# A change to a kernel

A Trainium2 kernel in raw Bass. Each change is traced through the code before it is run; then its result is given, and at the end why.

## The inputs

From the reference program:

~~~python
kernel_name = 'mk_xattn_ffn_d4_seqx_r4_135bb7'
~~~

The reference program's inputs, by name, type and shape:

~~~text
x: float32 [16, 112, 256]
ctx_1024: float32 [16, 375, 256]
mask_BxSxS2_bk1: bool [16, 112, 375]
mask_Bx1xS2_ik0: int32 [16, 1, 375]
L0_xattn_Wk: float32 [256, 256]
L0_xattn_bk: float32 [256]
L0_xattn_Wq: float32 [256, 256]
L0_xattn_bq: float32 [256]
L0_xattn_Wc: float32 [256, 256]
L0_xattn_bc: float32 [256]
L0_ffn_Wr: float32 [256, 8]
L0_ffn_W1: float32 [8, 256, 1024]
L0_ffn_b1: float32 [8, 1024]
L0_ffn_W2: float32 [8, 1024, 256]
L0_ffn_b2: float32 [8, 256]
L1_xattn_Wq: float32 [256, 16, 64]
L1_xattn_Wk: float32 [256, 16, 64]
L1_xattn_Wv: float32 [256, 16, 64]
L1_xattn_Wo: float32 [16, 64, 256]
L1_xattn_proj: float32 [128, 64]
L1_ffn_w1: float32 [8, 256, 128]
L1_ffn_b1: float32 [8, 128]
L1_ffn_w2: float32 [8, 128, 256]
L1_ffn_b2: float32 [8, 256]
L1_ffn_centroids: float32 [8, 256]
L1_ffn_w_route: float32 [8, 256]
L2_xattn_Wq: float32 [256, 1024]
L2_xattn_Wk: float32 [256, 1024]
L2_xattn_Wv: float32 [256, 1024]
L2_xattn_Wo: float32 [1024, 256]
L2_xattn_bo: float32 [256]
L2_ffn_rw1: float32 [256, 256]
L2_ffn_rb1: float32 [256]
L2_ffn_rw2: float32 [256, 8]
L2_ffn_rb2: float32 [8]
L2_ffn_ew1: float32 [8, 256, 512]
L2_ffn_eb1: float32 [8, 512]
L2_ffn_ew2: float32 [8, 512, 256]
L2_ffn_eb2: float32 [8, 256]
L3_xattn_Wq: float32 [256, 256]
L3_xattn_bq: float32 [256]
L3_xattn_Wk: float32 [256, 256]
L3_xattn_bk: float32 [256]
L3_xattn_Wv: float32 [256, 256]
L3_xattn_bv: float32 [256]
L3_xattn_Wo: float32 [256, 256]
L3_xattn_bo: float32 [256]
L3_ffn_Wg: float32 [256, 8]
L3_ffn_bg: float32 [8]
L3_ffn_W1: float32 [8, 256, 256]
L3_ffn_b1: float32 [8, 256]
L3_ffn_W2: float32 [8, 256, 256]
L3_ffn_b2: float32 [8, 256]
~~~

## The kernel

This version passes the check below. Parts that the changes do not touch are left out, as marked.

~~~python
from contextlib import ExitStack
import numpy as np
import concourse.bass as bass
from concourse import mybir
F32 = mybir.dt.float32
F16 = mybir.dt.float16
U32 = mybir.dt.uint32
ALU = mybir.AluOpType
ACT = mybir.ActivationFunctionType
AX = mybir.AxisListType
B, S, D = 16, 112, 256
SK, KT, KP = 375, 3, 125
DC = D // 128
H = 16
# ... lines 15 to 19 left out
NT = 21
LN_EPS = 1e-5
HI, LO = 0, 1
PARTS = ((LO, HI), (HI, LO), (HI, HI))
WS = 64.0
BIG = 1e30
class Mem:
    def __init__(self, nc, stack, tag):
        self.nc, self.stack, self.tag = nc, stack, tag
# ... lines 29 to 34 left out
    def sb(self, name, shape, dt=F32):
        return self.stack.enter_context(self.nc.sbuf_tensor(f"{self.tag}_{name}", shape, dt))
    def bank(self, name):
        return self.stack.enter_context(self.nc.psum_tensor(f"{self.tag}_{name}", [128, 512], F32))
    def sem(self, name):
        self.sems.append(self.nc.alloc_semaphore(f"{self.tag}_{name}"))
        return self.sems[-1]
# ... lines 42 to 52 left out
            def _(dve):
                dve.memset(zero[:, :], 0.0).then_inc(zeroed, 1)
            @block.sync
            def _(sp):
                sp.dma_start(X[:, :, :], x.rearrange("b s d -> s b d")).then_inc(x_in, 16)
                sp.wait_ge(x_in, 16)
                sp.wait_ge(zeroed, 1)
                for i in range(xg.shape[0] // 128 // ZR):
                    sp.dma_start(xg.rearrange("(i p j) d -> i p (j d)", p=128, j=ZR)[i], zero[:, :]).then_inc(cleared, 16)
            @block.gpsimd
            def _(pool):
                pool.memset(ident[:, :], 0.0).then_inc(blank, 1)
                pool.wait_ge(blank, 1)
                pool.affine_select(out=ident[:, :], in_=ident[:, :], compare_op=ALU.not_equal, fill=1.0,
                                   base=0, pattern=[[-1, 128]], channel_multiplier=1).then_inc(made, 1)
                pool.iota(iota8[:, :], pattern=[[1, E]], base=0, channel_multiplier=0,
                          allow_small_or_imprecise_dtypes=True).then_inc(made, 1)
def layernorm_phase(nc, tag, X, XT, ident, xn=None, fetch=None, prepare=None):
    HB = B // 2
    with ExitStack() as st:
# ... lines 73 to 82 left out
        xn_done, turned, evacuated, eps_done = (m.sem(n) for n in ("xn", "turned", "evac", "eps"))
        with nc.Block() as block:
            if fetch is not None:
                @block.sync
                def _(sp):
                    fetch(sp)
            if prepare is not None:
                @block.gpsimd
                def _(pool):
                    prepare(pool)
# ... lines 93 to 129 left out
            def _(pe):
                for g in range(G):
                    for c in range(DC):
                        for t in range(GT):
                            if c == 0:
                                pe.wait_ge(xn_done, g * GT + t + 1)
                            mm = pe.transpose(banks[g * DC + c][:, t * S:(t + 1) * S],
# ... lines 137 to 143 stand in the diff
    HB = 128 // step
    NB = H // HB
    VW = H * hd
    VN = min(VW, 512)
    kv = [("q", c, 0) for c in range(C)] + [("k", c, 0) for c in range(C)]
# ... lines 149 to 157 stand in the diff
        wk = m.sb("wk", [128, DC, H * hd])
        wv = m.sb("wv", [128, DC, VW]) if Wv is not None else None
        wo = m.sb("wo", [128, NB, D])
        bqT = m.sb("bqT", [128, C]) if bq is not None else None
        bkT = m.sb("bkT", [128, C]) if bk is not None else None
# ... lines 163 to 189 stand in the diff
            m.sem(n) for n in ("turned", "PT_done", "av", "y", "out", "x_done"))
        pool_waited, dve_waited, biased = m.sem("pool_waited"), m.sem("dve_waited"), m.sem("biased")
        half = NB // 2
        n_weights = 4 + (Wv is not None) + (bq is not None) + (bk is not None) + (bv is not None)
        if hd == 16:
# ... lines 195 to 208 stand in the diff
                if not (isinstance(b, int) and b < 2):
                    sp.wait_ge(av_done, H * (b - 1))
                sp.dma_start(v[:, u, :, :], ctx[b].rearrange("(j p) d -> p j d", p=KP)).then_inc(v_in[u], 16)
# ... lines 212 to 214 left out
        def fetch(sp):
# ... lines 216 to 229 left out
            if bk is not None:
                sp.dma_start(bkT[:, :], bk).then_inc(weights_in, 16)
            if bv is not None:
                sp.dma_start(bv_bc[:, :], bv.unsqueeze(0).to_broadcast([128, VW])).then_inc(weights_in, 16)
# ... lines 234 to 251 stand in the diff
        p_bank = [m.bank("p0"), m.bank("p1")]
# ... lines 253 to 294 stand in the diff
            @block.scalar
            def _(act):
                def evacuate(b, u, n):
# ... lines 298 to 318 stand in the diff
                        act.wait_ge(turned, H * b + h - 3)
# ... lines 320 to 322 left out
                def take_y(b, u, hf):
                    act.wait_ge(av_done, H * b + 8 * hf + 8)
                    if not (first(b) or (isinstance(b, int) and b == 1)) and hf == 0:
                        act.wait_ge(out_done, b - 1)
                    act.copy(yT[:, u, hf * half:(hf + 1) * half, :],
# ... lines 328 to 351 stand in the diff
                take_y(B - 1, 1, 1)
            @block.vector
            def _(dve):
                def make_mask(b, u):
                    dve.wait_ge(mask_in[u], 16 * (b // 2) + 16 if isinstance(b, int) else (b - u) * 8 + 16)
                    if mask_kind == "per_query":
                        dve.tensor_scalar(mask_add[:, u, :], mask_raw[:, u, :], BIG, None, ALU.mult).then_inc(mask_made, 1)
                    else:
                        dve.tensor_scalar(mask_add[:, u, :], mask_raw[:, u, :], 0, BIG, ALU.is_equal,
                                          ALU.mult).then_inc(mask_made, 1)
# ... lines 362 to 367 stand in the diff
                    dve.wait_ge(scored, H * b + h + 1)
# ... lines 369 to 392 left out
                def body(b, u):
# ... lines 394 to 416 stand in the diff
                    if kv[n][0] == "v" and bv is not None:
# ... lines 418 to 426 left out
            def _(pe):
                def project(b, u, n):
                    kind, c, w = kv[n]
                    out = p_bank[n % 2]
                    if n == 0:
                        pe.wait_ge(kc_in[u], 16 * (b // 2) + 16 if isinstance(b, int) else (b - u) * 8 + 16)
                        if not first(b):
                            pe.wait_ge(evacuated, NP * b)
                        if not first(b) and not (isinstance(b, int) and b == 1):
                            pe.wait_ge(x_done, b)
                    elif kind == "v" and bv is not None and kv[n - 1][0] == "k":
# ... lines 438 to 443 stand in the diff
                                           XT[:, i, bass.ds(b * S, S)], start=i == 0, stop=i == DC - 1)
# ... lines 445 to 447 left out
                        else:
                            mm = pe.matmul(out[0:KP, 0:VN], kc[:, u, i, c * KP:(c + 1) * KP],
                                           wv[:, i, w * VN:(w + 1) * VN], start=i == 0, stop=i == DC - 1)
# ... lines 451 to 463 stand in the diff
                        pe.wait_ge(PT_done, H * b + h - 1)
                    for j in range(KT):
                        mm = pe.transpose(t_bank[h % 2][0:KP, j * S:(j + 1) * S],
                                          P[:, h % 4, j * KP:(j + 1) * KP], ident[0:S, 0:S])
# ... lines 468 to 473 stand in the diff
                        pe.wait_ge(y_done, 2 * b - 1 + h // 8)
# ... lines 475 to 489 left out
                def body(b, u):
                    for h in range(H):
                        if h < H - 3:
# ... lines 493 to 514 stand in the diff
                weigh(B - 1, 1, H - 1)
                out_product(B - 1, 1)
def linear_attention_phase(nc, tag, X, XT, ident, ctxT, WqT, WkT, projT, Wv, Wo):
    DH, M, EPS = 64, 128, 1e-3
    RATIO = 1.0 / float(np.sqrt(M))
    NPAIR = H // 2
    KN = H * M // 512
    VN = H * DH // 512
    VC = DH + 1
    units = [("k", j, n) for j in range(KT) for n in range(KN)] + \
            [("v", j, n) for j in range(KT) for n in range(VN)] + [("q", g, 0) for g in range(H // 4)]
    NU, NK, NV = len(units), KT * KN, KT * VN
    with ExitStack() as st:
# ... lines 528 to 534 stand in the diff
        kc16 = m.sb("kc16", [128, 2, 2, DC, SK], F16)
        kvs = m.sb("kvs", [128, H, VC])
        rden = m.sb("rden", [128, 4 * S])
# ... lines 538 to 543 stand in the diff
        kc_in = [m.sem("kc_in0"), m.sem("kc_in1")]
        ones_made, unit_done, k_evac, v_evac, q_evac = (
            m.sem(n) for n in ("ones", "unit", "k_evac", "v_evac", "q_evac"))
        kvs_done, kvs_evac, nd_done, rden_done, att_done, out_done, x_done = (
            m.sem(n) for n in ("kvs_done", "kvs_evac", "nd", "rden", "att", "out", "x_done"))
        with ExitStack() as st2:
# ... lines 550 to 565 left out
            u_bank = [m.bank(f"u{i}") for i in range(4)]
# ... lines 567 to 572 stand in the diff
                    pe.wait_ge(proj_in, 32)
                    n = 0
                    for w in range(2):
                        for pr in range(NPAIR):
# ... lines 577 to 596 stand in the diff
                    act.wait_ge(fold_evac, n + 1)
# ... lines 598 to 611 stand in the diff
        kp16 = m.sb("kp16", [KP, 2, KT, H * M], F16)
# ... lines 613 to 620 left out
        first = lambda b: isinstance(b, int) and b == 0
        last = lambda b: isinstance(b, int) and b == B - 1
        with nc.Block() as block:
            @block.sync
            def _(sp):
                def body(b, u):
                    sp.wait_ge(kc_split, b - 1)
                    sp.dma_start(kc[:, u, :, :], ctxT[b].rearrange("(c p) s -> p c s", p=128)).then_inc(kc_in[u], 16)
                with sp.Fori(1, B // 2) as i:
                    body(i * 2, 0)
                    body(i * 2 + 1, 1)
# ... lines 632 to 635 left out
                def low(b, u):
                    pool.wait_ge(kc_hi, b + 1)
                    pool.tensor_tensor(kc16[:, u, LO, :, :], kc[:, u, :, :], kc16[:, u, HI, :, :],
                                       ALU.subtract).then_inc(kc_split, 1)
# ... lines 640 to 645 left out
                def body(b, u):
                    for n in range(NK):
                        feature_low(b, u, n)
                    if not last(b):
                        low(b + 1, 1 - u)
# ... lines 651 to 654 left out
                def high(b, u):
                    act.wait_ge(kc_in[u], 16 * (b // 2) + 16 if isinstance(b, int) else (b - u) * 8 + 16)
                    if not (isinstance(b, int) and b < 2):
                        act.wait_ge(unit_done, NU * (b - 2) + NK + NV)
                    act.copy(kc16[:, u, HI, :, :], kc[:, u, :, :]).then_inc(kc_hi, 1)
# ... lines 660 to 681 left out
            def _(dve):
# ... lines 683 to 699 left out
                def body(b, u):
# ... lines 701 to 707 left out
                    for n in range(NK, NK + NV):
                        _, j, w = units[n]
                        dve.wait_ge(v_evac, NV * b + n - NK + 1)
                        dve.scalar_tensor_tensor(v16[:, LO, j, w * 8:(w + 1) * 8, 0:DH],
                                                 u_bank[(u * NU + n) % 4][0:KP, 0:512].rearrange("p (h d) -> p h d", d=DH),
                                                 1.0 / WS, v16[:, HI, j, w * 8:(w + 1) * 8, 0:DH], ALU.mult,
                                                 ALU.subtract).then_inc(v_low, 1)
                    if not first(b):
# ... lines 716 to 722 stand in the diff
# ... lines 723 to 725 left out
            def _(pe):
# ... lines 727 to 736 left out
                def unit(b, u, n):
# ... lines 738 to 742 left out
                    out = u_bank[(u * NU + n) % 4]
# ... lines 744 to 752 stand in the diff
                        for a, z in PARTS:
# ... lines 754 to 797 left out
                def body(b, u):
# ... lines 799 to 808 left out
                    for n in range(NK + NV, NU):
                        unit(b, u, n)
# ... lines 811 to 817 stand in the diff
                num_den(B - 1, 1, 1)
                out_product(B - 1)
def router_phase(nc, tag, X, XT, gates, ident, iota8, kind, b2, Wr=None, bias=None, cent=None,
                 rw1=None, rb1=None, hots=None, weights=None, xn=None, add_xn=False):
# ... lines 822 to 836 left out
        weights_in, added, logits_done, link, exp_done, sub_done, gates_done = (
            m.sem(n) for n in ("weights_in", "added", "logits", "link", "exp", "sub", "gates"))
# ... lines 839 to 877 left out
                def _(pool):
                    for t in range(B):
                        pool.tensor_tensor(X[:, t, :], X[:, t, :], xn[:, t, :], ALU.add).then_inc(added, 1)
# ... lines 881 to 1084 left out
                def body(i):
                    for s in range(SG):
                        hidden(i, s)
                        if s > 0:
                            output(i, s - 1)
                        elif not peeled(i):
                            output_prev(i)
# ... lines 1092 to 1137 left out
        before = m.sb("before", [S, S])
# ... lines 1139 to 1177 left out
            def _(pe):
                pe.wait_ge(made, 4)
                pe.wait_ge(hot_done, 1)
                pe.matmul(prefix_bank[0:S, 0:B * E], before[:, :], hot[:, :, :].rearrange("s b e -> s (b e)"),
                          start=True, stop=True).then_inc(counted, 1)
                pe.matmul(total_bank[0:S, 0:B * E], ones[:, :], hot[:, :, :].rearrange("s b e -> s (b e)"),
                          start=True, stop=True).then_inc(counted, 1)
# ... lines 1185 to 1264 left out
            def _(pool):
                with pool.Fori(0, TURNS) as i:
                    for s in range(R):
                        pool.wait_ge(y_done, (i * R + s + 1) * MT)
                        pool.dma_start(yg_t[:, bass.ds((i * R + s) * MT, MT), :], y[:, s, :, :]).then_inc(stored[s], 16)
                for s in range(R):
                    pool.wait_ge(stored[s], 16 * TURNS)
# ... lines 1272 to 1348 left out
def combine_phase(nc, tag, X, yg, slots, weights):
    K = len(slots)
# ... lines 1351 to 1357 left out
            def _(pool):
                for n in range(K * B):
                    k, b = divmod(n, B)
                    pool.indirect_dma_start(
                        out=got[:, n, :], out_offset=None, in_=yg[:, :],
                        in_offset=bass.IndirectOffsetOnAxis(ap=slots[k][:, b:b + 1], axis=0)).then_inc(fetched[n % 8], 16)
                    if n >= 7:
                        pool.wait_ge(fetched[(n - 7) % 8], 16 * ((n - 7) // 8 + 1))
            @block.vector
            def _(dve):
                for n in range(K * B):
                    k, b = divmod(n, B)
                    dve.wait_ge(fetched[n % 8], 16 * (n // 8 + 1))
                    if k > 0:
                        dve.wait_ge(x_done, (k - 1) * B + b + 1)
                    dve.scalar_tensor_tensor(out=X[:, b, :], in0=got[:, n, :], scalar=weights[k][:, b:b + 1],
                                             in1=X[:, b, :], op0=ALU.mult, op1=ALU.add).then_inc(x_done, 1)
                dve.wait_ge(x_done, K * B)
# ... lines 1376 to 1381 left out
            def _(sp):
                sp.dma_start(out.rearrange("b s d -> s b d"), X[:, :, :]).then_inc(stored, 16)
                sp.wait_ge(stored, 16)
                sp.wait_ge(cleared, 16 * (NT * 256 // 128 // ZR))
def build(nc, a, out, stop=8):
    with ExitStack() as st:
        m = Mem(nc, st, "all")
        X = m.sb("X", [S, B, D])
        XT = m.sb("XT", [128, DC, B * S])
# ... lines 1391 to 1393 left out
        xg = nc.dram_tensor("rows", (NT * 256, D), F32, kind="Internal").ap()
# ... lines 1395 to 1400 stand in the diff
                m2 = Mem(nc, st2, f"s{t}")
# ... lines 1402 to 1412 left out
                experts_phase(nc, f"f{t}", rows, rows_out, tile_expert, ident, W1, b1, W2, F, func, TS)
# ... lines 1414 to 1420 stand in the diff
        def sub2():
            linear_attention_phase(nc, "a2", X, XT, ident, a["ctxT"], a["L1_WqT"], a["L1_WkT"], a["L1_projT"],
                                   a["L1_Wv"], a["L1_Wo"])
        def sub3():
            router_phase(nc, "r3", X, XT, gates, ident, iota8, "cos", a["L1_ffn_b2"], Wr=a["L1_wrT"],
                         cent=a["L1_ffn_centroids"])
# ... lines 1427 to 1433 stand in the diff
                       a["L2_ffn_rw2"], bias=a["L2_ffn_rb2"], add_xn=True, rw1=a["L2_ffn_rw1"], rb1=a["L2_rb1"])
# ... lines 1435 to 1441 stand in the diff
        first_sub, stop = stop if isinstance(stop, tuple) else (0, stop)
# ... lines 1443 to 1478 left out
~~~

## The check

Each version is built for the chip and then run in the instruction-level simulator with its race detector on. The run must end, and the outputs must be finite and agree with the reference within bounds. A version can fail by a data race, a semaphore race, a deadlock, NaN or inf, wrong values, a read of memory that it has not written, or a refusal by the build. The simulator fills memory that was never written with NaN and refuses most reads of bytes that still belong to an earlier tile. The race detector takes semaphore waits and drains, with what follows from them, as order. Queue order serves between TensorE's matmuls and transposes, except in the row-tile case below; on another engine it does not order a compute instruction's write after an earlier compute instruction's read, whatever the distance. It also counts as data races, when nothing orders them, two engines on one PSUM bank and 32-partition quadrant, reads included; two matmuls from different row tiles of one tiling mode into one bank and quadrant; and two Pool instructions in which different Q7 cores both read or both write the same 16 partitions, the cores being counted from each operand's start partition. A wait on an engine's compute instruction covers its earlier compute instructions. Most reads of SBUF or PSUM bytes last written under another tensor's name are refused, padding included.

## Change 1, to the kernel above

~~~diff
--- before.py
+++ after.py
@@ -137,7 +137,7 @@
                                               xn[:, g * GT + t, c * 128:(c + 1) * 128], ident[0:S, 0:S])
                         mm.then_inc(turned, 1)
 def attention_phase(nc, tag, X, XT, ident, ctxT, Wq, Wk, Wo, bo, bq=None, bk=None, Wv=None, bv=None,
-                    ctx=None, hd=16, mask=None, mask_kind=None):
+                    ctx=None, scratch=None, hd=16, mask=None, mask_kind=None):
     C = H * hd // 128
     HC = H // C
     step = 32 if hd == 16 else 64
@@ -149,9 +149,18 @@
     if Wv is not None:
         kv += [("v", j, n) for j in range(KT) for n in range(VW // VN)]
     NP = len(kv)
-    per_step = -(-NP // 11)
     scale = -float(hd) ** -0.5
-    NQ = C
+    QK = 2 * C
+    if hd == 16:
+        NPASS, KH = 1, H // 2
+        q_slots = [(0, 64 * r + 16 * i, r, 2, (HI, LO, HI)[i]) for r in range(2) for i in range(3)]
+        k_slots = [(0, 64 * r + 16 * i, r, 2, (HI, HI, LO)[i]) for r in range(2) for i in range(3)]
+    else:
+        NPASS, KH = 2, H
+        q_slots = [(n, 64 * i, 0, 1, (HI, LO)[n]) for n in range(2) for i in range(2)]
+        k_slots = [(0, 64 * i, 0, 1, (HI, LO)[i]) for i in range(2)]
+    NSLOT = len(q_slots) + len(k_slots)
+    split = hd == 64
     with ExitStack() as st:
         m = Mem(nc, st, tag)
         wq = m.sb("wq", [128, DC, H * hd])
@@ -163,27 +172,30 @@
         bv_bc = m.sb("bv_bc", [128, VW]) if bv is not None else None
         bo_bc = m.sb("bo_bc", [S, D])
         kc = m.sb("kc", [128, 2, DC, SK])
-        q_raw = m.sb("q_raw", [128, 2, C, S]) if hd == 16 else None
-        head_of = m.sb("head_of", [128, HC]) if hd == 16 else None
-        q = m.sb("q", [128, 2, H, S])
-        k = m.sb("k", [128, 2, C, SK])
+        if split:
+            kc16 = m.sb("kc16", [128, 2, 2, DC, SK], F16)
+            wk16 = m.sb("wk16", [128, 2, DC, H * hd], F16)
+            wv16 = m.sb("wv16", [128, 2, DC, VW], F16)
+        q = m.sb("q", [128, 2, NPASS, H, S], F16)
+        k = m.sb("k", [128, 2, KH, SK], F16)
+        q_dram, k_dram = scratch
         v = m.sb("v", [KP, 2, KT, VW])
         least = m.sb("least", [S, 2, H])
         total = m.sb("total", [S, 2, H])
         inv = m.sb("inv", [S, 2, H])
-        P = m.sb("P", [S, 4, SK])
-        PT = m.sb("PT", [KP, 2, KT, S])
-        yT = m.sb("yT", [128, 2, NB, S])
         if mask is not None:
             mask_raw = m.sb("mask_raw", [S, 2, SK], mask.dtype)
             mask_add = m.sb("mask_add", [S, 2, SK])
             masked = m.sb("masked", [S, 2, SK])
-        weights_in, zeroed, heads_made = m.sem("weights_in"), m.sem("zeroed"), m.sem("heads_made")
+        weights_in, zeroed = m.sem("weights_in"), m.sem("zeroed")
+        stack_in = [m.sem("stack_in0"), m.sem("stack_in1")]
+        parts_made, parts_out, bias_scaled = (m.sem(n) for n in ("parts_made", "parts_out", "bias_scaled"))
         kc_in = [m.sem("kc_in0"), m.sem("kc_in1")]
         v_in = [m.sem("v_in0"), m.sem("v_in1")]
         mask_in = [m.sem("mask_in0"), m.sem("mask_in1")]
         mask_made = m.sem("mask_made")
-        projected, evacuated, q_made = m.sem("projected"), m.sem("evacuated"), m.sem("q_made")
+        w_hi, w_split, kc_hi, kc_split = (m.sem(n) for n in ("w_hi", "w_split", "kc_hi", "kc_split"))
+        projected, evacuated = m.sem("projected"), m.sem("evacuated")
         scored, least_done, exp_done, inv_done, P_done = (
             m.sem(n) for n in ("scored", "least", "exp", "inv", "P_done"))
         turned, PT_done, av_done, y_done, out_done, x_done = (
@@ -195,14 +207,23 @@
             n_weights += 3
         def bodies(eng, body):
             body(0, 0)
-            with eng.Fori(0, (B - 2) // 2) as i:
+            with eng.Fori(0, (B - 4) // 2) as i:
                 body(i * 2 + 1, 1)
                 body(i * 2 + 2, 0)
-            body(B - 1, 1)
+            for b in range(B - 3, B):
+                body(b, b % 2)
         first = lambda b: isinstance(b, int) and b == 0
         last = lambda b: isinstance(b, int) and b == B - 1
-        def units(h):
-            return range(h * per_step, min((h + 1) * per_step, NP)) if h < 12 else ()
+        PER = 2 if hd == 64 else 1
+        QK_STEP, OUT_STEP = (H - QK // PER, 6) if hd == 64 else (10, 6)
+        def units(b, h):
+            n = QK + h - 1
+            if QK <= n < NP and not last(b):
+                return [(b + 1, n)]
+            n = PER * (h - QK_STEP)
+            if 0 <= n < QK and not (isinstance(b, int) and b >= B - 2):
+                return [(b + 2, n + i) for i in range(PER)]
+            return []
         def load(sp, b, u):
             sp.dma_start(kc[:, u, :, :], ctxT[b].rearrange("(c p) s -> p c s", p=128)).then_inc(kc_in[u], 16)
             if ctx is not None:
@@ -234,18 +255,17 @@
             load(sp, 0, 0)
             load(sp, 1, 1)
         def prepare(pool):
-            pool.memset(q[:, :, :, :], 0.0).then_inc(zeroed, 1) if hd == 64 else \
+            if hd == 16:
                 pool.memset(wo[:, :, :], 0.0).then_inc(zeroed, 1)
-            if hd == 16:
-                pool.memset(head_of[:, :], scale).then_inc(heads_made, 1)
-                pool.wait_ge(heads_made, 1)
-                pool.affine_select(out=head_of[:, :], in_=head_of[:, :], compare_op=ALU.is_ge, fill=0.0,
-                                   base=0, pattern=[[-hd, HC]], channel_multiplier=1).then_inc(heads_made, 1)
-                pool.wait_ge(heads_made, 2)
-                pool.affine_select(out=head_of[:, :], in_=head_of[:, :], compare_op=ALU.is_ge, fill=0.0,
-                                   base=hd - 1, pattern=[[hd, HC]], channel_multiplier=-1).then_inc(heads_made, 1)
-                pool.wait_ge(heads_made, 3)
+                pool.memset(q[:, :, :, :, :], 0.0).then_inc(zeroed, 1)
+                pool.memset(k[:, :, :, :], 0.0).then_inc(zeroed, 1)
         layernorm_phase(nc, tag + "n", X, XT, ident, fetch=fetch, prepare=prepare)
+        P = m.sb("P", [S, 4, SK])
+        PT = m.sb("PT", [KP, 2, KT, S])
+        yT = m.sb("yT", [128, 2, NB, S])
+        raw = m.sb("raw", [128, 2, SK])
+        q_parts = m.sb("q_parts", [128, 2, C, S], F16)
+        k_parts = m.sb("k_parts", [128, 2, C, SK], F16)
         s_bank = [m.bank("s0"), m.bank("s1")]
         t_bank = [m.bank("t0"), m.bank("t1")]
         y_bank = [m.bank("y0"), m.bank("y1")]
@@ -253,42 +273,89 @@
         with nc.Block() as block:
             @block.sync
             def _(sp):
+                def stack(b, u):
+                    if not (isinstance(b, int) and b < 2):
+                        sp.wait_ge(stack_in[u], 16 * NSLOT * (b // 2) if isinstance(b, int) else (b - u) * (8 * NSLOT))
+                    sp.wait_ge(parts_made, QK * (b + 1))
+                    rows = lambda d: d[u].rearrange("n (c p) s -> p n c s", p=128)
+                    for part in range(2):
+                        sp.dma_start(rows(q_dram)[:, part], q_parts[:, part, :, :]).then_inc(parts_out, 16)
+                        sp.dma_start(rows(k_dram)[:, part], k_parts[:, part, :, :]).then_inc(parts_out, 16)
+                    sp.wait_ge(parts_out, (b + 1) * 64)
+                    if not (isinstance(b, int) and b < 2):
+                        sp.wait_ge(scored, H * (b - 1))
+                    elif hd == 16:
+                        sp.wait_ge(zeroed, 3)
+                    for dram, out, slots in ((q_dram, q, q_slots), (k_dram, k, k_slots)):
+                        heads = dram[u].rearrange("n (h d) s -> n d h s", d=hd)
+                        for n, p0, h0, by, part in slots:
+                            if out is q:
+                                dst = q[p0:p0 + hd, u, n, h0::by, :]
+                            else:
+                                dst = k[p0:p0 + hd, u, :, :]
+                            sp.dma_start(dst, heads[part][:, h0::by, :]).then_inc(stack_in[u], 16)
                 def body(b, u):
-                    sp.wait_ge(projected, NP * (b - 1))
+                    stack(b - 1, 1 - u)
+                    if split:
+                        sp.wait_ge(kc_split, b - 1)
+                    else:
+                        sp.wait_ge(projected, NP * (b - 1))
                     if mask is not None:
                         sp.wait_ge(mask_made, b - 1)
                     load(sp, b, u)
-                with sp.Fori(1, B // 2) as i:
+                stack(0, 0)
+                body(2, 0)
+                body(3, 1)
+                with sp.Fori(2, B // 2) as i:
                     body(i * 2, 0)
                     body(i * 2 + 1, 1)
+                stack(B - 1, 1)
             @block.gpsimd
             def _(pool):
-                def spread_q(b, u, c):
-                    pool.wait_ge(evacuated, NP * b + c + 1)
-                    pool.tensor_tensor(q[:, u, c * HC:(c + 1) * HC, :],
-                                       q_raw[:, u, c, :].unsqueeze(1).to_broadcast([128, HC, S]),
-                                       head_of[:, :].unsqueeze(2).to_broadcast([128, HC, S]),
-                                       ALU.mult).then_inc(q_made, 1)
+                def part(b, n):
+                    kind, c, _ = kv[n]
+                    width, parts = (S, q_parts) if kind == "q" else (SK, k_parts)
+                    pool.wait_ge(evacuated, NP * b + n + 1)
+                    pool.tensor_tensor(parts[:, LO, c, :], raw[:, n % 2, 0:width], parts[:, HI, c, :],
+                                       ALU.subtract).then_inc(parts_made, 1)
                 def scale_P(b, u, h):
                     pool.wait_ge(inv_done, H * b + h + 1)
                     pool.sem_inc(pool_waited, 1)
                     pool.tensor_scalar(P[:, h % 4, :], P[:, h % 4, :], inv[:, u, h:h + 1], 1.0,
                                        ALU.mult, ALU.mult).then_inc(P_done, 1)
+                def low(b, u):
+                    pool.wait_ge(kc_hi, b + 1)
+                    pool.tensor_tensor(kc16[:, u, LO, :, :], kc[:, u, :, :], kc16[:, u, HI, :, :],
+                                       ALU.subtract).then_inc(kc_split, 1)
                 def body(b, u):
                     for h in range(H):
+                        if h == QK_STEP - 2 and split and not (isinstance(b, int) and b >= B - 2):
+                            low(b + 2, u)
                         if h == 12:
                             pool.tensor_tensor(X[:, b, :], X[:, b, :], bo_bc[:, :], ALU.add).then_inc(biased, 1)
-                        for n in units(h):
-                            if hd == 16 and kv[n][0] == "q" and not last(b):
-                                spread_q(b + 1, 1 - u, kv[n][1])
                         if h < H - 2:
                             scale_P(b, u, h + 2)
                         elif not last(b):
                             scale_P(b + 1, 1 - u, h + 2 - H)
+                        if h > 0:
+                            for b2, n in units(b, h - 1):
+                                if n < QK:
+                                    part(b2, n)
+                        elif not first(b):
+                            for b2, n in units(b - 1, H - 1):
+                                if n < QK:
+                                    part(b2, n)
                 pool.wait_ge(weights_in, 16 * n_weights)
-                if hd == 16:
-                    for c in range(C):
-                        spread_q(0, 0, c)
+                if split:
+                    low(0, 0)
+                if bq is not None:
+                    pool.tensor_scalar(bqT[:, :], bqT[:, :], scale, None, ALU.mult).then_inc(bias_scaled, 1)
+                for n in range(QK):
+                    part(0, n)
+                if split:
+                    low(1, 1)
+                for n in range(QK):
+                    part(1, n)
                 scale_P(0, 0, 0)
                 scale_P(0, 0, 1)
                 bodies(pool, body)
@@ -298,21 +365,29 @@
                     kind, c, w = kv[n]
                     act.wait_ge(projected, NP * b + n + 1)
                     src = p_bank[n % 2]
-                    if kind == "q" and hd == 16:
-                        if not first(b):
-                            act.wait_ge(q_made, NQ * b)
-                        act.activation(q_raw[:, u, c, :], src[:, 0:S], ACT.Identity,
-                                       bias=bqT[:, c:c + 1]).then_inc(evacuated, 1)
-                    elif kind == "q":
-                        act.mul(q[0:64, u, 2 * c, :], src[0:64, 0:S], scale)
-                        act.mul(q[64:128, u, 2 * c + 1, :], src[64:128, 0:S], scale).then_inc(evacuated, 1)
-                    elif kind == "k" and bk is not None:
-                        act.activation(k[:, u, c, :], src[:, 0:SK], ACT.Identity,
-                                       bias=bkT[:, c:c + 1]).then_inc(evacuated, 1)
-                    elif kind == "k":
-                        act.copy(k[:, u, c, :], src[:, 0:SK]).then_inc(evacuated, 1)
+                    if kind != "v":
+                        if not (first(b) and n < 2):
+                            act.wait_ge(parts_made, QK * b + n - 1)
+                        width, by = (S, scale) if kind == "q" else (SK, 1.0 / WS if split else 1.0)
+                        bias = bqT if kind == "q" else bkT
+                        if n == 0 and not first(b):
+                            act.wait_ge(parts_out, b * 64)
+                        parts = q_parts if kind == "q" else k_parts
+                        for dst in (parts[:, HI, c, :], raw[:, n % 2, 0:width]):
+                            if bias is not None:
+                                mv = act.activation(dst, src[:, 0:width], ACT.Identity, bias=bias[:, c:c + 1], scale=by)
+                            else:
+                                mv = act.mul(dst, src[:, 0:width], by)
+                        mv.then_inc(evacuated, 1)
                     elif bv is None:
-                        act.copy(v[:, u, c, w * VN:(w + 1) * VN], src[0:KP, 0:VN]).then_inc(evacuated, 1)
+                        if not (isinstance(b, int) and b < 2):
+                            act.wait_ge(av_done, H * (b - 1))
+                        act.mul(v[:, u, c, w * VN:(w + 1) * VN], src[0:KP, 0:VN], 1.0 / WS).then_inc(evacuated, 1)
+                def high(b, u):
+                    act.wait_ge(kc_in[u], 16 * (b // 2) + 16 if isinstance(b, int) else (b - u) * 8 + 16)
+                    if not (isinstance(b, int) and b < 2):
+                        act.wait_ge(projected, NP * (b - 1))
+                    act.copy(kc16[:, u, HI, :, :], kc[:, u, :, :]).then_inc(kc_hi, 1)
                 def exp(b, u, h):
                     act.wait_ge(least_done, H * b + h + 1)
                     if not (first(b) and h < 4):
@@ -328,24 +403,33 @@
                              y_bank[hf][:, 0:half * S].rearrange("p (n s) -> p n s", n=half)).then_inc(y_done, 1)
                 def body(b, u):
                     for h in range(H):
+                        if h == QK_STEP - 2 and split and not (isinstance(b, int) and b >= B - 2):
+                            high(b + 2, u)
                         if h < H - 3:
                             exp(b, u, h + 3)
                         elif not last(b):
                             exp(b + 1, 1 - u, h + 3 - H)
-                        if not last(b):
-                            for n in units(h):
-                                if not (kv[n][0] == "v" and bv is not None):
-                                    evacuate(b + 1, 1 - u, n)
+                        for b2, n in units(b, h):
+                            if not (kv[n][0] == "v" and bv is not None):
+                                evacuate(b2, 1 - u if n >= QK else u, n)
                         if h == 1 and not first(b):
                             take_y(b - 1, 1 - u, 1)
                         if h == 9:
                             take_y(b, u, 0)
-                if hd == 64:
-                    act.wait_ge(zeroed, 1)
+                if bq is not None:
+                    act.wait_ge(bias_scaled, 1)
                 act.wait_ge(weights_in, 16 * n_weights)
+                if split:
+                    high(0, 0)
+                    act.mul(wk16[:, HI, :, :], wk[:, :, :], WS).then_inc(w_hi, 1)
+                    act.mul(wv16[:, HI, :, :], wv[:, :, :], WS).then_inc(w_hi, 1)
                 for n in range(NP):
                     if not (kv[n][0] == "v" and bv is not None):
                         evacuate(0, 0, n)
+                if split:
+                    high(1, 1)
+                for n in range(QK):
+                    evacuate(1, 1, n)
                 for h in range(3):
                     exp(0, 0, h)
                 bodies(act, body)
@@ -362,6 +446,8 @@
                 def value_bias(b, u, n):
                     _, j, w = kv[n]
                     dve.wait_ge(projected, NP * b + n + 1)
+                    if not (isinstance(b, int) and b < 2):
+                        dve.wait_ge(av_done, H * (b - 1))
                     dve.tensor_tensor(v[:, u, j, w * VN:(w + 1) * VN], p_bank[n % 2][0:KP, 0:VN],
                                       bv_bc[0:KP, w * VN:(w + 1) * VN], ALU.add).then_inc(evacuated, 1)
                 def least_of(b, u, h):
@@ -394,23 +480,28 @@
                     for h in range(H):
                         if mask is not None and h == 2 and not last(b):
                             make_mask(b + 1, 1 - u)
+                        if h < H - 3:
+                            least_of(b, u, h + 3)
+                        elif not last(b):
+                            least_of(b + 1, 1 - u, h + 3 - H)
                         if h < H - 2:
                             invert(b, u, h + 2)
                         elif not last(b):
                             invert(b + 1, 1 - u, h + 2 - H)
-                        if h < H - 3:
-                            least_of(b, u, h + 3)
-                        elif not last(b):
-                            least_of(b + 1, 1 - u, h + 3 - H)
-                        if not last(b):
-                            for n in units(h):
-                                if kv[n][0] == "v" and bv is not None:
-                                    value_bias(b + 1, 1 - u, n)
+                        for b2, n in units(b, h):
+                            if kv[n][0] == "v" and bv is not None:
+                                value_bias(b2, 1 - u, n)
                         take_PT(b, u, h)
-                        if h == 13 and not first(b):
+                        if h == OUT_STEP + 1 and not first(b):
                             add_out(b - 1, 1 - u)
                 dve.memset(y_bank[0][:, :], 0.0).then_inc(x_done, 1)
                 dve.memset(y_bank[1][:, :], 0.0).then_inc(x_done, 1)
+                if split:
+                    dve.wait_ge(weights_in, 16 * n_weights)
+                    for n, (w, w16) in enumerate(((wk, wk16), (wv, wv16))):
+                        dve.wait_ge(w_hi, n + 1)
+                        dve.scalar_tensor_tensor(w16[:, LO, :, :], w[:, :, :], WS, w16[:, HI, :, :], ALU.mult,
+                                                 ALU.subtract).then_inc(w_split, 1)
                 if mask is not None:
                     make_mask(0, 0)
                 for n in range(NP):
@@ -438,6 +529,22 @@
                         pe.wait_ge(evacuated, NP * b + n)
                     elif n >= 2:
                         pe.wait_ge(evacuated, NP * b + n - 1)
+                    if split and kind != "q":
+                        pe.wait_ge(w_split, 1 + (kind == "v"))
+                        pe.wait_ge(kc_split, b + 1)
+                        n_mm = 0
+                        for x, z in PARTS:
+                            for i in range(DC):
+                                flags = dict(start=n_mm == 0, stop=n_mm == len(PARTS) * DC - 1)
+                                if kind == "k":
+                                    mm = pe.matmul(out[:, 0:SK], wk16[:, z, i, c * 128:(c + 1) * 128],
+                                                   kc16[:, u, x, i, :], **flags)
+                                else:
+                                    mm = pe.matmul(out[0:KP, 0:VN], kc16[:, u, x, i, c * KP:(c + 1) * KP],
+                                                   wv16[:, z, i, w * VN:(w + 1) * VN], **flags)
+                                n_mm += 1
+                        mm.then_inc(projected, 1)
+                        return
                     for i in range(DC):
                         if kind == "q":
                             mm = pe.matmul(out[:, 0:S], wq[:, i, c * 128:(c + 1) * 128],
@@ -451,13 +558,13 @@
                     mm.then_inc(projected, 1)
                 def score(b, u, h):
                     if h == 0:
-                        pe.wait_ge(evacuated, NP * (b + 1))
-                        if hd == 16:
-                            pe.wait_ge(q_made, NQ * (b + 1))
+                        pe.wait_ge(stack_in[u], 16 * NSLOT * (b // 2 + 1) if isinstance(b, int) else (b - u + 2) * (8 * NSLOT))
                     if not (first(b) and h < 2):
                         pe.wait_ge(exp_done if mask is None else least_done, H * b + h - 1)
-                    pe.matmul(s_bank[h % 2][0:S, 0:SK], q[:, u, h, :], k[:, u, h // HC, :],
-                              start=True, stop=True).then_inc(scored, 1)
+                    for n in range(NPASS):
+                        mm = pe.matmul(s_bank[h % 2][0:S, 0:SK], q[:, u, NPASS - 1 - n, h, :], k[:, u, h * KH // H, :],
+                                       start=n == 0, stop=n == NPASS - 1)
+                    mm.then_inc(scored, 1)
                 def turn(b, u, h):
                     pe.wait_ge(P_done, H * b + h + 1)
                     if not (first(b) and h < 2):
@@ -468,6 +575,8 @@
                     mm.then_inc(turned, 1)
                 def weigh(b, u, h):
                     pe.wait_ge(PT_done, H * b + h + 1)
+                    if h == 0:
+                        pe.wait_ge(evacuated, NP * (b + 1))
                     if h == 0 and ctx is not None:
                         pe.wait_ge(v_in[u], 16 * (b // 2) + 16 if isinstance(b, int) else (b - u) * 8 + 16)
                     if h % 8 == 0 and not first(b):
@@ -493,22 +602,24 @@
                             score(b, u, h + 3)
                         elif not last(b):
                             score(b + 1, 1 - u, h + 3 - H)
-                        todo = list(units(h)) if not last(b) else []
+                        todo = [(b2, 1 - u if n >= QK else u, n) for b2, n in units(b, h)]
                         if todo:
-                            project(b + 1, 1 - u, todo.pop(0))
+                            project(*todo.pop(0))
                         turn(b, u, h)
                         if h > 0:
                             weigh(b, u, h - 1)
                         elif not first(b):
                             weigh(b - 1, 1 - u, H - 1)
-                        for n in todo:
-                            project(b + 1, 1 - u, n)
-                        if h == 13 and not first(b):
+                        for unit in todo:
+                            project(*unit)
+                        if h == OUT_STEP and not first(b):
                             out_product(b - 1, 1 - u)
                 pe.wait_ge(weights_in, 16 * n_weights)
                 pe.wait_ge(x_done, 2)
                 for n in range(NP):
                     project(0, 0, n)
+                for n in range(QK):
+                    project(1, 1, n)
                 for h in range(3):
                     score(0, 0, h)
                 bodies(pe, body)
@@ -528,7 +639,8 @@
         m = Mem(nc, st, tag)
         wkf = m.sb("wkf", [128, 2, DC, H * M], F16)
         wv16 = m.sb("wv16", [128, 2, DC, H * DH], F16)
-        wqf = m.sb("wqf", [128, DC, H * M])
+        wqf = m.sb("wqf", [128, 2, DC, H * M], F16)
+        XT16 = m.sb("XT16", [128, 2, DC, B * S], F16)
         wv = m.sb("wv", [128, DC, H * DH])
         wo = m.sb("wo", [128, NPAIR, D])
         kc = m.sb("kc", [128, 2, DC, SK])
@@ -538,6 +650,7 @@
         attT = m.sb("attT", [128, NPAIR, S])
         fold_in, proj_zero, proj_in, folded, fold_evac = (
             m.sem(n) for n in ("fold_in", "proj_zero", "proj_in", "folded", "fold_evac"))
+        x_hi, x_split = m.sem("x_hi"), m.sem("x_split")
         weights_in, fold_low, wv_split = m.sem("weights_in"), m.sem("fold_low"), m.sem("wv_split")
         kc_hi, kc_split = m.sem("kc_hi"), m.sem("kc_split")
         k_hi, k_low, v_low = m.sem("k_hi"), m.sem("k_low"), m.sem("v_low")
@@ -567,6 +680,10 @@
             kvs_bank = [m.bank("kvs0"), m.bank("kvs1")]
             num_bank, den_bank = m.bank("num"), m.bank("den")
             with nc.Block() as block:
+                @block.gpsimd
+                def _(pool):
+                    pool.wait_ge(x_hi, 1)
+                    pool.tensor_tensor(XT16[:, LO, :, :], XT[:, :, :], XT16[:, HI, :, :], ALU.subtract).then_inc(x_split, 1)
                 @block.tensor
                 def _(pe):
                     pe.wait_ge(fold_in, 32)
@@ -577,20 +694,21 @@
                             for c in range(DC):
                                 if n >= 4:
                                     pe.wait_ge(fold_evac, n - 3)
-                                    pe.wait_ge(fold_low, min(n - 3, NPAIR * DC))
+                                    pe.wait_ge(fold_low, n - 3)
                                 pe.matmul(u_bank[n % 4][:, 0:2 * M], wT[:, w, pr, c * 128:(c + 1) * 128], pp[:, :],
                                           start=True, stop=True).then_inc(folded, 1)
                                 n += 1
                 @block.scalar
                 def _(act):
+                    act.copy(XT16[:, HI, :, :], XT[:, :, :]).then_inc(x_hi, 1)
                     n = 0
                     for w in range(2):
                         for pr in range(NPAIR):
                             for c in range(DC):
                                 act.wait_ge(folded, n + 1)
                                 cols = slice(pr * 2 * M, (pr + 1) * 2 * M)
-                                act.mul(wkf[:, HI, c, cols] if w == 0 else wqf[:, c, cols], u_bank[n % 4][:, 0:2 * M],
-                                        RATIO * WS if w == 0 else RATIO).then_inc(fold_evac, 1)
+                                act.mul((wkf, wqf)[w][:, HI, c, cols], u_bank[n % 4][:, 0:2 * M],
+                                        RATIO * WS).then_inc(fold_evac, 1)
                                 n += 1
                     act.wait_ge(weights_in, 32)
                     act.mul(wv16[:, HI, :, :], wv[:, :, :], WS).then_inc(fold_evac, 1)
@@ -598,14 +716,15 @@
                 @block.vector
                 def _(dve):
                     n = 0
-                    for pr in range(NPAIR):
-                        for c in range(DC):
-                            dve.wait_ge(fold_evac, n + 1)
-                            cols = slice(pr * 2 * M, (pr + 1) * 2 * M)
-                            dve.scalar_tensor_tensor(wkf[:, LO, c, cols], u_bank[n % 4][:, 0:2 * M], RATIO * WS,
-                                                     wkf[:, HI, c, cols], ALU.mult, ALU.subtract).then_inc(fold_low, 1)
-                            n += 1
-                    dve.wait_ge(fold_evac, 2 * n + 1)
+                    for wf in (wkf, wqf):
+                        for pr in range(NPAIR):
+                            for c in range(DC):
+                                dve.wait_ge(fold_evac, n + 1)
+                                cols = slice(pr * 2 * M, (pr + 1) * 2 * M)
+                                dve.scalar_tensor_tensor(wf[:, LO, c, cols], u_bank[n % 4][:, 0:2 * M], RATIO * WS,
+                                                         wf[:, HI, c, cols], ALU.mult, ALU.subtract).then_inc(fold_low, 1)
+                                n += 1
+                    dve.wait_ge(fold_evac, n + 1)
                     dve.scalar_tensor_tensor(wv16[:, LO, :, :], wv[:, :, :], WS, wv16[:, HI, :, :], ALU.mult,
                                              ALU.subtract).then_inc(wv_split, 1)
         kp = m.sb("kp", [KP, 4, 512])
@@ -716,7 +835,7 @@
                         add_out(b - 1)
                     for g in range(H // 4):
                         take(b, u, NK + NV + g, qp[:, u, 4 * g:4 * g + 4, :].rearrange("p n s -> p (n s)"),
-                             128, 4 * S, q_evac)
+                             128, 4 * S, q_evac, WS)
                 bodies(dve, body)
                 divide(B - 1, 1, 0)
                 divide(B - 1, 1, 1)
@@ -744,9 +863,13 @@
                     if kind == "q":
                         for hh in range(4):
                             h = 4 * j + hh
-                            for c in range(DC):
-                                mm = pe.matmul(out[:, hh * S:(hh + 1) * S], wqf[:, c, h * M:(h + 1) * M],
-                                               XT[:, c, bass.ds(b * S, S)], start=c == 0, stop=c == DC - 1)
+                            n_mm = 0
+                            for a, z in PARTS:
+                                for c in range(DC):
+                                    mm = pe.matmul(out[:, hh * S:(hh + 1) * S], wqf[:, z, c, h * M:(h + 1) * M],
+                                                   XT16[:, a, c, bass.ds(b * S, S)], start=n_mm == 0,
+                                                   stop=n_mm == len(PARTS) * DC - 1)
+                                    n_mm += 1
                     else:
                         wt = wkf if kind == "k" else wv16
                         n_mm = 0
@@ -811,7 +934,8 @@
                     sum_keys(b, u)
                 pe.wait_ge(weights_in, 32)
                 pe.wait_ge(wv_split, 1)
-                pe.wait_ge(fold_low, NPAIR * DC)
+                pe.wait_ge(fold_low, 2 * NPAIR * DC)
+                pe.wait_ge(x_split, 1)
                 pe.wait_ge(ones_made, 2)
                 bodies(pe, body)
                 num_den(B - 1, 1, 0)
@@ -1395,6 +1519,10 @@
         yg = nc.dram_tensor("expert_rows", (NT * 256, D), F32, kind="Internal").ap()
         zero, zeroed, cleared = m.sb("zero", [128, ZR * D]), m.sem("zeroed"), m.sem("cleared")
         load_phase(nc, a["x"], X, ident, iota8, zero, zeroed, cleared, xg)
+        def scratch(hd):
+            return [nc.dram_tensor(f"{n}_parts{hd}", (2, 2, H * hd, w), F16, kind="Internal").ap()
+                    for n, w in (("q", S), ("k", SK))]
+        scratch16, scratch64 = scratch(16), scratch(64)
         def sparse_ffn(t, kind, W1, b1, W2, b2, F, func, Wr, bias=None, add_xn=False, rw1=None, rb1=None):
             K, TS = (2, 256) if kind == "two" else (1, 128)
             with ExitStack() as st2:
@@ -1414,7 +1542,7 @@
                 combine_phase(nc, f"c{t}", X, rows_out, slots, weights)
         def sub0():
             attention_phase(nc, "a0", X, XT, ident, a["ctxT"], a["L0_WqT"], a["L0_WkT"], a["L0_WcT"], a["L0_xattn_bc"],
-                            bq=a["L0_bq"], bk=a["L0_bk"], ctx=a["ctx_1024"], hd=16)
+                            bq=a["L0_bq"], bk=a["L0_bk"], ctx=a["ctx_1024"], scratch=scratch16, hd=16)
         def sub1():
             sparse_ffn(1, "prob", a["L0_ffn_W1"], a["L0_b1"], a["L0_ffn_W2"], a["L0_ffn_b2"], 1024, ACT.Gelu,
                        a["L0_ffn_Wr"])
@@ -1427,7 +1555,7 @@
             ffn_phase(nc, "f3", X, XT, gates, a["L1_ffn_w1"], a["L1_b1"], a["L1_ffn_w2"], 128, ACT.Gelu)
         def sub4():
             attention_phase(nc, "a4", X, XT, ident, a["ctxT"], a["L2_xattn_Wq"], a["L2_xattn_Wk"],
-                            a["L2_xattn_Wo"], a["L2_xattn_bo"], Wv=a["L2_xattn_Wv"], hd=64,
+                            a["L2_xattn_Wo"], a["L2_xattn_bo"], Wv=a["L2_xattn_Wv"], scratch=scratch64, hd=64,
                             mask=a["mask_BxSxS2_bk1"], mask_kind="per_query")
         def sub5():
             sparse_ffn(5, "two", a["L2_ffn_ew1"], a["L2_b1"], a["L2_ffn_ew2"], a["L2_ffn_eb2"], 512, ACT.Silu,
@@ -1435,7 +1563,7 @@
         def sub6():
             attention_phase(nc, "a6", X, XT, ident, a["ctxT"], a["L3_xattn_Wq"], a["L3_xattn_Wk"],
                             a["L3_xattn_Wo"], a["L3_xattn_bo"], bq=a["L3_bq"], bk=a["L3_bk"], Wv=a["L3_xattn_Wv"],
-                            bv=a["L3_xattn_bv"], hd=16, mask=a["mask_Bx1xS2_ik0"], mask_kind="per_key")
+                            bv=a["L3_xattn_bv"], scratch=scratch16, hd=16, mask=a["mask_Bx1xS2_ik0"], mask_kind="per_key")
         def sub7():
             sparse_ffn(7, "one", a["L3_ffn_W1"], a["L3_b1"], a["L3_ffn_W2"], a["L3_ffn_b2"], 256, ACT.Gelu,
                        a["L3_ffn_Wg"], bias=a["L3_ffn_bg"])
~~~

### Trace

**Step 1. The diff in order.**
- `attention_phase` gains `scratch`. `per_step` and `NQ` go; `QK`, `NPASS`, `KH`, slot lists, `NSLOT` and `split` come in.
- Buffers: `q_raw`, `head_of` go; `q`, `k` become F16; `kc16`, `wk16`, `wv16`, `raw`, `q_parts`, `k_parts` are new; `P`, `PT`, `yT` move after layernorm.
- Semaphores: `heads_made`, `q_made` go; `stack_in`, `parts_made`, `parts_out`, `bias_scaled`, `w_hi`, `w_split`, `kc_hi`, `kc_split` are new.
- `bodies` peels 13, 14, 15; `units(b, h)` gives V units of b+1 and QK units of b+2.
- SP adds `stack`; Pool adds `part` and `low`; ACT adds `high` and double evacuation; DVE swaps `least_of` and `invert`; PE gets split projections, new scores and out step 6.
- Linear phase: `wqf` becomes two F16 parts, plus `XT16`, `x_hi`, `x_split`, `fold_low` up to 32, and `WS` passed to `take`.
- `build`: DRAM scratch tensors, passed to three calls.

**Step 2. Do the stacked operands give the right product?**
For hd=16, even heads have q parts (HI, LO, HI) at rows 0, 16, 32 and k parts (HI, HI, LO) on the same rows. Odd heads use rows 64 to 111. `k` index `h * KH // H` is h//2. Rows 48–63 and 112–127 are zeroed by both memsets, and the opposite parity's q rows stay zero. For hd=64, pass 0 holds q HI in both halves, pass 1 q LO in both; k holds HI above LO. All four products come out. Both operands are F16 with 128 rows.

**Step 3. Scale and bias.**
q is `scale*src + bqT`, with `bqT` multiplied by `scale` first under `bias_scaled`. That equals the removed `(src + bq) * scale`. k for hd=64 takes 1/WS because `wk16` carries 64; q uses unsplit `wq` and takes none. V takes 1/WS, and the only V without `bv` is a4, which is split. The values agree.

**Step 4. Does the unit schedule cover everything once?**
a4: C=8, QK=16, NP=22. V units n=16..21 fall at h=1..6 for b+1; QK pairs at h=8..15 for b+2. a6: QK=4, NP=7, V at h=1..3, QK at h=10..13. The prologue projects batch 0 fully and batch 1's QK. Body 0 does V of 1, QK of 2; body 13 QK of 15; body 14 V of 15 only. `Fori(0, 6)` gives 1..12. Projection order remains batch by batch, so `NP * b + n` counts hold.

**Step 5. Can `raw` or the parts be overwritten early?**
Evacuation n waits `parts_made >= QK*b+n-1`, which is parts up to n-2, the last reader of `raw[n%2]`. At b=1, n=0 it is QK-1, covering part QK-2, since QK is even. At n=0 `parts_out >= b*64` means all four DMAs of each earlier batch have landed. Pool's LO writes wait for `evacuated`, behind that wait. SP reads after `parts_made >= QK*(b+1)`, which implies ACT's HI writes.

**Step 6. DRAM and stacked buffers.**
`stack(2,0)` waits `stack_in[0] >= 16*NSLOT`, one stack; symbolic b=4 waits 32*NSLOT, two. Reads follow `parts_out >= (b+1)*64`. Writes into `q[u]`, `k[u]` wait `scored >= H*(b-1)`, through batch b-2. Several DMAs share one semaphore, a hazard of the Trainium skill's DMA page, but only full totals are awaited, and the next stack starts after the old total. PE waits `(b-u+2)*8*NSLOT`: b=2 gives 32*NSLOT. The order holds.

**Step 7. kc16 and kc.**
`high(b+2)` waits `projected >= NP*(b+1)`, all projections of batch b. `low` follows through `kc_hi`, and k matmuls wait `kc_split >= b+1`. SP reloads `kc` at `kc_split >= b-1`, meaning batch b-2 is split. For b=2, that is 1, met by `low(0,0)`.

**Step 8. Is there a cycle?**
Body 0, hd=64, h=6: `high(2,0)` needs load(2), behind stack(0), stack(1). Those need 32 parts, all in Pool's prologue. Evacuation (1,0) waits `parts_out` 64, from stack(0), which needs only batch 0.
At h=9 ACT evacuates n=2 and needs part 0. Pool does it after `scale_P` for head 11, which needs `invert(11)`, which needs exp(11), issued at ACT step 8. DVE reaches it after `least_of(12)`, fed by PE's first action in step 9. No loop.
In a0, load(2)'s v DMA waits for `av_done` 16, reached in body 1 at h=0, but its kc DMA is issued earlier, so project(2,0) in body 0 is fed. stack(2) comes after that and before evacuation (3,0) at h=10.

**Step 9. v and the semaphore with two incrementers.**
V evacuation of b+1 waits `av_done >= H*b`; the last weigh of b-1 is at body b, h=0. The V work starts at h=1. In a6 both ACT and DVE raise `evacuated`, but the first V project waits for all q/k evacuations and the next batch's n=0 for all V. `weigh` at h=0 takes over the removed `evacuated` wait.

**Step 10. Does the DVE swap lose an order?**
`masked` has two slots; if it is indexed by parity, `least_of(h+3)` must follow exp(h+1). The previous step's `invert(h+1)` supplies that if it waits for exp, as its use of the total requires. Lines 369–392 are left out.

**Step 11. out_product at h=6.**
Its waits and bank are left out. At body b, h=6, PE has projected through the last V of b+1, the same completed set that the old h=13 had. `project(b+2, 0)` waits `x_done >= b+2`, met by `add_out(b-1)` at h=7, before h=8 or 10. Newly integer arguments 12 and 13 could matter in an unseen branch; that remains unknown.

**Step 12. Linear phase.**
PE bank reuse at n waits both `fold_evac` and `fold_low` at n-3, up to 28. ACT raises `fold_evac` 33 times; DVE ends with `n + 1` = 33. The main block waits `fold_low` 32 and `x_split` 1. `XT16` LO follows `x_hi`. The six matmuls per head start once and stop once, and each head's group closes before the next. `take`'s eighth argument is unseen.

**Step 13. Space in a4.**
Six 8192-byte weights give 49152; `bo_bc` 1024; `kc` and `kc16` 12000; `q` 14336; `k` 24000; `v` 24576; masks 6750. That is 131838. `P`, `PT`, `yT`, `raw` and parts add 34440, giving 166278. X, XT and `ident` bring 197510 of about 212,800 bytes. `zero` has an unseen ZR, so the total cannot be closed. The late allocation reuses layernorm's space, and every late buffer is written before use.

**Step 14. Weighing.**
No printed line leads to a fault. The riskiest new access is the DRAM round trip through `q_dram`/`k_dram`, closed by `sp.wait_ge(parts_out, (b + 1) * 64)` and PE's `stack_in` wait. Remaining risks are SBUF space and integer branches in unseen lines. The forecast is a pass.

Verdict before the run: it passes the check (chance of passing: 77 in 100).

### Result

The version passed the check.

## Why change 1 passed

A near version deadlocked:

~~~text
DeadlockException: Deadlock detected!
simulate(): machine quiescent with 51 timeline(s) still parked — deadlock:
  core 0 I-10296: parked on SemWait { wait: SyncWait { sync_type: semaphore, id: 106, ant_name: Some("a4_parts_made"), wait_mode: sem_ge_imm, wait_value: Some(16), wait_reg: None }, receive_overhead_ns: 0 }
  core 0 I-10440: parked on SemWait { wait: SyncWait { sync_type: semaphore, id: 118, ant_name: Some("a4_kc_hi"), wait_mode: sem_ge_imm, wait_value: Some(2), wait_reg: None }, receive_overhead_ns: 35 }
[cut]
~~~

From that version to this one (the hunks that bear on the fault; 4 others are left out):

~~~diff
--- before.py
+++ after.py
@@ -348,10 +349,12 @@
                 if split:
                     low(0, 0)
-                    low(1, 1)
                 if bq is not None:
                     pool.tensor_scalar(bqT[:, :], bqT[:, :], scale, None, ALU.mult).then_inc(bias_scaled, 1)
-                for b in range(2):
-                    for n in range(QK):
-                        part(b, n)
+                for n in range(QK):
+                    part(0, n)
+                if split:
+                    low(1, 1)
+                for n in range(QK):
+                    part(1, n)
                 scale_P(0, 0, 0)
                 scale_P(0, 0, 1)
~~~

The easiest place to break is Pool's prologue in a4. `high(1, 1)` stands on ACT after every batch 0 evacuation, and `evacuate(0, 0, n)` for the q and k units from n=2 waits `parts_made >= n - 1`. Pool must therefore make the batch 0 parts that those waits ask for before it waits for the second `kc_hi`. The passing order does so: `low(0, 0)`, then `part(0, n)` for 16 units, then `low(1, 1)`, then `part(1, n)`.

The near version ran `low(1, 1)` straight after `low(0, 0)`. The message shows it: I-10440 parked on `a4_kc_hi` at 2, which is that `low(1, 1)`, and I-10296 on `a4_parts_made` at 16, which matches `stack(0, 0)` waiting `QK * (b + 1)`. ACT was likely parked at n=2 on `parts_made` 1; the list is cut. The cycle is Pool waiting for `high(1, 1)`, ACT for `part(0, 0)`, and that part behind Pool's own wait.

The rule comes from the code: each engine's stream reaches a later instruction only past its earlier waits. The four other hunks between the versions are not printed, and their separate effect is not run.

On a chip. No chip run of this version is shown, and a pass in the simulator leaves that open.

The trace in hindsight. The forecast was right. Step 8 carried the decision, but it covered the dangerous prologue only with "all in Pool's prologue". It never set `low(1, 1)` against ACT's `high(1, 1)` and the `parts_made` waits of batch 0, which is the pair the near version got wrong. Its later cycles, for h=6 and h=9, hold.

The recount gives: QK=16 and NP=22 in a4, 4 and 7 in a6; 33 `fold_evac` increments; 166278 and 197510 bytes for the listed buffers.

Steps 10, 11, 12 and 13 leaned on left-out lines: the wait in `invert`, the out product's waits, `take`'s last argument and ZR. The pass settles that space suffices, and in the simulator that the integer branches for 12 and 13 work.

To carry over. When prologue work for two batches is added on several engines, write out each engine's order and check that no wait for batch 1 stands ahead of the batch 0 work that the engine signalling it still needs.
